# A change to a kernel

A Trainium2 kernel in raw Bass. Each change is traced through the code before it is run; then its result is given, and at the end why.

## The inputs

From the reference program:

~~~python
kernel_name = 'mk_dlrm_tower_d1_rec_r8_e9a13f'
~~~

The reference program's inputs, by name, type and shape:

~~~text
r_dense_features: float32 [2048, 128]
ids: int32 [2048, 26]
tbl_0: float32 [1000, 128]
tbl_1: float32 [12500, 128]
tbl_2: float32 [12500, 128]
tbl_3: float32 [12500, 128]
tbl_4: float32 [1000, 128]
tbl_5: float32 [1000, 128]
tbl_6: float32 [1000, 128]
tbl_7: float32 [125000, 128]
tbl_8: float32 [1000, 128]
tbl_9: float32 [12500, 128]
tbl_10: float32 [12500, 128]
tbl_11: float32 [1250, 128]
tbl_12: float32 [12500, 128]
tbl_13: float32 [1000, 128]
tbl_14: float32 [1000, 128]
tbl_15: float32 [12500, 128]
tbl_16: float32 [12500, 128]
tbl_17: float32 [1000, 128]
tbl_18: float32 [1250, 128]
tbl_19: float32 [12500, 128]
tbl_20: float32 [1000, 128]
tbl_21: float32 [1000, 128]
tbl_22: float32 [1250, 128]
tbl_23: float32 [1000, 128]
tbl_24: float32 [1250, 128]
tbl_25: float32 [1000, 128]
W_top1: float32 [479, 512]
b_top1: float32 [512]
W_top2: float32 [512, 256]
b_top2: float32 [256]
W_top3: float32 [256, 1]
~~~

## The kernel

This version passes the check below.

~~~python
import concourse.bass as bass
from concourse import mybir
from contextlib import ExitStack
def dlrm_tower_kernel(nc, dense, ids, gather_tables, ids_by_table, select_tables, w1, b1, w2, b2, w3, out):
    fp32 = mybir.dt.float32
    fp32r = mybir.dt.float32r
    i32 = mybir.dt.int32
    ALU = mybir.AluOpType
    ACT = mybir.ActivationFunctionType
    P = 128
    BATCH, D = dense.shape
    GATHERED = len(gather_tables)
    SELECTED = len(select_tables)
    RF = GATHERED + 1
    F = RF + SELECTED
    FC = F - 1
    HID1, HID2 = w2.shape
    QUADS = 4
    Q = P // QUADS
    HALVES = 4
    GROUP = HALVES * P
    GROUPS = BATCH // GROUP
    BATCHES = GROUPS + 1
    PAIRS = F * (F - 1) // 2
    ZC = 3
    ZK = PAIRS // ZC
    KC = ZC + 1
    M1, M2 = HID1 // P, HID2 // P
    BANK = 512
    PER = 4
    PAIR = 2 * P
    TB = -(-RF // PER)
    SB = -(-SELECTED // 2)
    PB = SB + 2 * TB
    TG = 2 * PB
    FB = 4
    TR = select_tables[0].shape[0]
    CHUNKS = 8
    TP = TR // CHUNKS
    UNIT = 2
    RING = 4
    UNITS = SELECTED * CHUNKS // UNIT
    NB = P // QUADS // 2
    ZB = -(-FC // PER)
    TO_COLUMNS = ZB
    DENSE = TO_COLUMNS + ZC
    LAYER_1 = DENSE + 1
    LAYER_2 = LAYER_1 + M1
    LAYER_3 = LAYER_2 + M2
    SG = LAYER_3 + 1
    assert SB == 4 and TG % FB == 0 and SG % 2 == 0 and 2 * UNITS % RING == 0
    pair_at = [g * (g - 1) // 2 for g in range(F)]
    ctx = ExitStack()
    with ctx:
        def sb(name, shape, dt):
            return ctx.enter_context(nc.sbuf_tensor(name, shape, dt))
        def sem(name):
            return ctx.enter_context(nc.semaphore(name))
        identity = sb("identity", [P, P], fp32)
        ids_sb = sb("ids_sb", [P, HALVES, GATHERED], i32)
        rows = sb("rows", [P, 2, RF, D], fp32)
        features = sb("features", [P, PAIR * F], fp32)
        gram = sb("gram", [P, FC, P], fp32)
        scratch = sb("scratch", [P, QUADS * PAIRS], fp32)
        pairs = scratch[:, :].rearrange("p (s z) -> p s z", s=QUADS)
        relu1 = scratch[:, 0:2 * GROUP].rearrange("p (a n) -> p a n", a=2)
        h2 = scratch[:, 0:M2 * GROUP].rearrange("p (m n) -> p m n", m=M2)
        STAGES = 3
        staging = [gram[:, 8 * i:8 * i + 8, :].rearrange("p a b -> p (a b)") for i in range(STAGES)]
        table_hi = sb("table_hi", [P, SELECTED, CHUNKS, D], fp32r)
        table_lo = sb("table_lo", [P, SELECTED, CHUNKS, D], fp32r)
        row_number_i = sb("row_number_i", [P, CHUNKS], i32)
        row_number = sb("row_number", [P, CHUNKS], fp32)
        ids_all = sb("ids_all", [P, SELECTED, PAIR], i32)
        one_hot = sb("one_hot", [P, RING, UNIT, PAIR], fp32r)
        dense_rows = sb("dense_rows", [P, HALVES, D], fp32)
        x_hi = sb("x_hi", [P, KC, GROUP], fp32r)
        x_lo = sb("x_lo", [P, KC, GROUP], fp32r)
        w1_hi = sb("w1_hi", [P, KC, HID1], fp32r)
        w1_lo = sb("w1_lo", [P, KC, HID1], fp32r)
        w2_hi = sb("w2_hi", [P, M1, HID2], fp32r)
        w2_lo = sb("w2_lo", [P, M1, HID2], fp32r)
        w3_sb = sb("w3_sb", [P, M2], fp32)
        b1_sb = sb("b1_sb", [P, M1], fp32)
        b2_sb = sb("b2_sb", [P, M2], fp32)
        h1_hi = sb("h1_hi", [P, M1, GROUP], fp32r)
        h1_lo = sb("h1_lo", [P, M1, GROUP], fp32r)
        y_sb = sb("y_sb", [1, GROUP], fp32)
        feat_ps = ctx.enter_context(nc.psum_tensor("feat_ps", [P, FB, BANK], fp32))
        gram_ps = ctx.enter_context(nc.psum_tensor("gram_ps", [P, 2, BANK], fp32))
        stage_ps = ctx.enter_context(nc.psum_tensor("stage_ps", [P, 2, BANK], fp32))
        ids_in = [sem(f"ids_in{h}") for h in range(HALVES)]
        dense_in = [sem(f"dense_in{s}") for s in range(2)]
        gathered = [[sem(f"gathered{s}_{k}") for k in range(TB)] for s in range(2)]
        gathers_begun = sem("gathers_begun")
        loads_begun = sem("loads_begun")
        dense_rows_in = sem("dense_rows_in")
        act_dma = sem("act_dma")
        weights_in = sem("weights_in")
        weights_hi = sem("weights_hi")
        weights_split = sem("weights_split")
        staged = [sem(f"staged{i}") for i in range(STAGES)]
        ids_all_in = sem("ids_all_in")
        row_number_written = sem("row_number_written")
        row_number_ready = sem("row_number_ready")
        one_hot_ready = sem("one_hot_ready")
        one_hot_used = sem("one_hot_used")
        identity_zero = sem("identity_zero")
        identity_ready = sem("identity_ready")
        gram_cleared = sem("gram_cleared")
        table_hi_ready = sem("table_hi_ready")
        table_split = sem("table_split")
        rows_transposed = sem("rows_transposed")
        feat_copied = [sem(f"feat_copied{b}") for b in range(FB)]
        gram_done = sem("gram_done")
        gram_copied = [sem(f"gram_copied{b}") for b in range(2)]
        stage_done = sem("stage_done")
        stage_copied = [sem(f"stage_copied{b}") for b in range(2)]
        x_hi_ready = sem("x_hi_ready")
        h1_hi_ready = sem("h1_hi_ready")
        h1_split = sem("h1_split")
        y_copied = sem("y_copied")
        block = ctx.enter_context(nc.Block())
        def wait(eng, semaphore, count):
            if not (isinstance(count, int) and count <= 0):
                eng.wait_ge(semaphore, count)
        def bank_features(k):
            return PER * k, min(RF, PER * (k + 1))
        def pair_steps(with_stages):
            t = [("table", x) for x in range(SELECTED)]
            n = ("next table", 0)
            r = [("rows", 0, k) for k in range(TB)]
            q = [("rows", 1, k) for k in range(TB)]
            g = [("gram", half, b) for half in range(2) for b in range(2)]
            s = [("stage", i) for i in range(SG)]
            if with_stages == "rest":
                return [t[0], r[0], t[1], s[13], r[1], t[2], r[2], t[3], s[14], r[3], t[4], r[4], t[5], s[15],
                        t[6], t[7], s[16], q[0], g[0], g[1],
                        q[1], s[17], q[2], q[3], q[4], n, g[2], g[3]]
            until_gram = [t[0], r[0], t[1], s[0], r[1], t[2], r[2], t[3], s[1], r[3], t[4], s[2], r[4], t[5], s[3],
                          t[6], s[4], t[7], s[5], s[6], q[0], g[0], g[1]]
            if with_stages == "all":
                return until_gram + [s[7], s[8], s[9], s[10], q[1], s[11], s[12], q[2], s[13], s[14],
                                     q[3], s[15], s[16], q[4], n, g[2], s[17], g[3]]
            return until_gram + [s[7], s[8], q[1], s[9], s[10], q[2], s[11], q[3], s[12], q[4], n, g[2], g[3]]
        opened = [step for step in pair_steps("none")
                  if step[0] == "rows" or (step[0] == "table" and step[1] % 2 == 0)]
        assert len(opened) == PB
        def selected_bank(j, x):
            return PB * j + opened.index(("table", x - x % 2))
        def row_bank(j, half, k):
            return PB * j + opened.index(("rows", half, k))
        weights_after = [("table", 4), ("table", 7), ("gram", 0, 1), ("gram", 1, 1)]
        by_vector = [(0, TB - 1), (1, 1), (1, 3)]
        features_by_feature = features[:, :].rearrange("p (b f) -> p f b", f=F)
        def batch_columns(B):
            if isinstance(B, int) and B == 0:
                return 0, P // 2
            if isinstance(B, int) and B == BATCHES - 1:
                return P // 2, P // 2
            return 0, P
        w1_pairs = w1[0:PAIRS, :].rearrange("(c k) n -> k c n", k=ZK)
        def scratch_as(parts, c, n):
            return scratch[0:parts, 0:c * n].rearrange("p (c n) -> p c n", c=c)
        weights = [(w1_pairs[:, 0:2, :], scratch_as(ZK, 2, HID1), w1_hi[0:ZK, 0:2, :], w1_lo[0:ZK, 0:2, :]),
                   (w1_pairs[:, 2:3, :], scratch_as(ZK, 1, HID1), w1_hi[0:ZK, 2:3, :], w1_lo[0:ZK, 2:3, :]),
                   (w1[PAIRS:PAIRS + D, :], scratch[:, 0:HID1], w1_hi[:, ZC, :], w1_lo[:, ZC, :]),
                   (w2.rearrange("(c k) n -> k c n", k=P), scratch_as(P, M1, HID2), w2_hi[:, :, :], w2_lo[:, :, :])]
        @block.sync
        def _(sp):
            def wait_apart(semaphore, count):
                wait(sp, semaphore, count)
                sp.sem_inc(loads_begun, 1)
            def load_half(G, h):
                r0 = G * GROUP + h * P
                wait_apart(rows_transposed, TB * (HALVES * G + h - 3))
                sp.dma_start(ids_sb[:, h, :], ids[bass.ds(r0, P), :]).then_inc(ids_in[h], 16)
                wait_apart(rows_transposed, TB * (HALVES * G + h - 2) + 1)
                sp.dma_start(rows[:, h % 2, 0, :], dense[bass.ds(r0, P), :]).then_inc(dense_in[h % 2], 16)
            def load_ids_all(G, j):
                r0 = G * GROUP + j * PAIR
                wait_apart(one_hot_ready, UNITS * (2 * G + j))
                sp.dma_start(ids_all[:, :, :],
                             ids_by_table[:, bass.ds(r0, PAIR)].partition_broadcast(P)
                             ).then_inc(ids_all_in, 16)
            def load_dense_rows(G, j):
                r0 = G * GROUP + j * PAIR
                wait_apart(stage_done, SG * (G - 1 + j) + DENSE + 1 if not isinstance(G, int) or G > 0 else 0)
                sp.dma_start(dense_rows[:, 2 * j:2 * j + 2, :],
                             dense[bass.ds(r0, PAIR), :].rearrange("(h p) d -> p h d", p=P)
                             ).then_inc(dense_rows_in, 16)
            def load_weights(n):
                wait(sp, weights_split, n)
                sp.dma_start(weights[n][1], weights[n][0]).then_inc(weights_in, 16)
            load_half(0, 0)
            for x in range(SELECTED):
                wait(sp, table_split, x - STAGES + 1)
                table = select_tables[x].rearrange("(p c) d -> p (c d)", c=CHUNKS)
                for p0, p1 in ((0, TP // 16 * 16), (TP // 16 * 16, TP)):
                    sp.dma_start(staging[x % STAGES][p0:p1, :], table[p0:p1, :]).then_inc(staged[x % STAGES], 16)
                if x == 0:
                    load_ids_all(0, 0)
                if x == 1:
                    load_half(0, 1)
                if x == 4:
                    load_half(0, 2)
            load_weights(0)
            load_weights(1)
            load_ids_all(0, 1)
            load_half(0, 3)
            load_weights(2)
            load_dense_rows(0, 0)
            load_weights(3)
            with sp.Fori(1, GROUPS) as G:
                load_half(G, 0)
                load_ids_all(G, 0)
                load_half(G, 1)
                load_dense_rows(G, 0)
                load_half(G, 2)
                load_ids_all(G, 1)
                load_dense_rows(G - 1, 1)
                load_half(G, 3)
            load_dense_rows(GROUPS - 1, 1)
        @block.gpsimd
        def _(pool):
            nc.gpsimd.memset(identity[:, :], 0.0).then_inc(identity_zero, 1)
            pool.wait_ge(identity_zero, 1)
            nc.gpsimd.affine_select(out=identity[:, :], in_=identity[:, :], compare_op=ALU.not_equal, fill=1.0,
                                    base=0, pattern=[[-1, P]], channel_multiplier=1).then_inc(identity_ready, 1)
            nc.gpsimd.iota(row_number_i[:, :], pattern=[[1, CHUNKS]], base=0, channel_multiplier=CHUNKS
                           ).then_inc(row_number_written, 1)
            def gathers(G):
                for h in range(HALVES):
                    pool.wait_ge(ids_in[h], 16 * G + 16)
                    for k in range(TB):
                        wait(pool, rows_transposed, TB * (HALVES * G + h - 2) + k + 1)
                        nc.gpsimd.sem_inc(gathers_begun, 1)
                        first, end = bank_features(k)
                        for f in range(max(first, 1), end):
                            nc.gpsimd.indirect_dma_start(
                                rows[:, h % 2, f, :], None, gather_tables[f - 1],
                                bass.IndirectOffsetOnAxis(ids_sb[:, h, f - 1:f], 0)
                            ).then_inc(gathered[h % 2][k], 16)
            gathers(0)
            with pool.Fori(1, GROUPS) as G:
                gathers(G)
        @block.tensor
        def _(pe):
            def transpose_rows(G, j, half, k):
                use = 2 * G + j + 1
                i = row_bank(j, half, k)
                first, end = bank_features(k)
                if k == 0:
                    pe.wait_ge(dense_in[half], 16 * use)
                pe.wait_ge(gathered[half][k], 16 * (end - max(first, 1)) * use)
                wait(pe, feat_copied[i % FB], TG // FB * G + i // FB)
                for f in range(first, end):
                    last = nc.tensor.transpose(feat_ps[:, i % FB, (f - first) * P:(f - first + 1) * P],
                                               rows[:, half, f, :], identity[:, :])
                last.then_inc(rows_transposed, 1)
            def select_feature(G, j, x):
                i = selected_bank(j, x)
                if x % 2 == 0:
                    wait(pe, feat_copied[i % FB], TG // FB * G + i // FB)
                if isinstance(G, int) and G == 0 and j == 0:
                    pe.wait_ge(table_split, x + 1)
                for c in range(CHUNKS):
                    u = UNITS * j + (x * CHUNKS + c) // UNIT
                    if c % UNIT == 0:
                        pe.wait_ge(one_hot_ready, 2 * UNITS * G + u + 1)
                    for table in (table_hi, table_lo):
                        last = nc.tensor.matmul(feat_ps[:, i % FB, (x % 2) * PAIR:(x % 2 + 1) * PAIR],
                                                table[0:TP, x, c, :], one_hot[0:TP, u % RING, c % UNIT, :],
                                                start=(c == 0 and table is table_hi),
                                                stop=(c == CHUNKS - 1 and table is table_lo))
                    if c % UNIT == UNIT - 1:
                        last.then_inc(one_hot_used, 1)
            def gram_matrices(G, j, half, b):
                h = 2 * j + half
                if b == 0:
                    needed = [row_bank(j, half, TB - 1)] + [selected_bank(j, x) for x in range(SELECTED)]
                    for r in range(FB):
                        pe.wait_ge(feat_copied[r], TG // FB * G + (max(needed) - r + FB) // FB)
                wait(pe, gram_copied[b], HALVES * G + h)
                for m in range(NB):
                    for s in range(QUADS):
                        at = (P * half + QUADS * (NB * b + m) + s) * F
                        last = nc.tensor.matmul(gram_ps[Q * s:Q * s + FC, b, m * FC:(m + 1) * FC],
                                                features[:, at:at + FC], features[:, at + 1:at + F],
                                                start=True, stop=True)
                last.then_inc(gram_done, 1)
            def stage_bank_free(B, i):
                wait(pe, stage_copied[i % 2], SG // 2 * B + i // 2)
            def pairs_to_rows(B, k):
                n0, N = batch_columns(B)
                if k == 0:
                    for b in range(2):
                        pe.wait_ge(gram_copied[b], HALVES * B + (2 if n0 == 0 else 0))
                stage_bank_free(B, k)
                for n, g in enumerate(range(1 + PER * k, min(F, 1 + PER * (k + 1)))):
                    last = nc.tensor.transpose(stage_ps[0:N, k % 2, n * P:(n + 1) * P], gram[:, g - 1, n0:n0 + N],
                                               identity[:, :])
                last.then_inc(stage_done, 1)
            def pairs_to_columns(B, c):
                n0, N = batch_columns(B)
                if c == 0:
                    for b in range(2):
                        pe.wait_ge(stage_copied[b], SG // 2 * B + (TO_COLUMNS + 1 - b) // 2)
                i = TO_COLUMNS + c
                stage_bank_free(B, i)
                for s in range(QUADS):
                    last = nc.tensor.transpose(stage_ps[0:ZK, i % 2, s * N:(s + 1) * N],
                                               pairs[0:N, s, c * ZK:(c + 1) * ZK], identity[0:N, 0:N])
                last.then_inc(stage_done, 1)
            def dense_to_columns(B):
                n0, N = batch_columns(B)
                pe.wait_ge(dense_rows_in, 16 * (2 * B + (1 if n0 == 0 else 0)))
                stage_bank_free(B, DENSE)
                for h in range(N // Q):
                    last = nc.tensor.transpose(stage_ps[:, DENSE % 2, h * P:(h + 1) * P],
                                               dense_rows[:, n0 // Q + h, :], identity[:, :])
                last.then_inc(stage_done, 1)
            def split_products(out, w_hi, w_lo, x_hi, x_lo, chunks, width, rows_of, wait_for_chunk):
                steps = [(c, w, x) for c in range(chunks) for w, x in ((w_hi, x_hi), (w_hi, x_lo), (w_lo, x_hi))]
                for n, (c, w, x) in enumerate(steps):
                    k = rows_of(c)
                    if n % 3 == 0:
                        wait_for_chunk(c)
                    last = nc.tensor.matmul(out, w(c, k), x[0:k, c, 0:width], start=(n == 0), stop=(n == len(steps) - 1))
                return last
            def layer_1(B, m):
                W = QUADS * batch_columns(B)[1]
                def wait_for_chunk(c):
                    if m == 0:
                        i = TO_COLUMNS + c
                        pe.wait_ge(stage_copied[i % 2], SG // 2 * B + i // 2 + 1)
                if isinstance(B, int) and B == 0 and m == 0:
                    pe.wait_ge(weights_split, len(weights))
                    pe.wait_ge(act_dma, 3 * 16)
                stage_bank_free(B, LAYER_1 + m)
                cols = slice(m * P, (m + 1) * P)
                split_products(stage_ps[:, (LAYER_1 + m) % 2, 0:W], lambda c, k: w1_hi[0:k, c, cols],
                               lambda c, k: w1_lo[0:k, c, cols], x_hi, x_lo, KC, W,
                               lambda c: ZK if c < ZC else D, wait_for_chunk).then_inc(stage_done, 1)
            def layer_2(B, m):
                W = QUADS * batch_columns(B)[1]
                def wait_for_chunk(c):
                    if m == 0:
                        pe.wait_ge(h1_split, M1 * B + c + 1)
                stage_bank_free(B, LAYER_2 + m)
                cols = slice(m * P, (m + 1) * P)
                split_products(stage_ps[:, (LAYER_2 + m) % 2, 0:W], lambda c, k: w2_hi[0:k, c, cols],
                               lambda c, k: w2_lo[0:k, c, cols], h1_hi, h1_lo, M1, W,
                               lambda c: P, wait_for_chunk).then_inc(stage_done, 1)
            def layer_3(B):
                W = QUADS * batch_columns(B)[1]
                stage_bank_free(B, LAYER_3)
                for m in range(M2):
                    i = LAYER_2 + m
                    pe.wait_ge(stage_copied[i % 2], SG // 2 * B + i // 2 + 1)
                    last = nc.tensor.matmul(stage_ps[0:1, LAYER_3 % 2, 0:W], w3_sb[:, m:m + 1], h2[:, m, 0:W],
                                            start=(m == 0), stop=(m == M2 - 1))
                last.then_inc(stage_done, 1)
            def stage(B, i):
                if i < TO_COLUMNS:
                    pairs_to_rows(B, i)
                elif i < DENSE:
                    pairs_to_columns(B, i - TO_COLUMNS)
                elif i == DENSE:
                    dense_to_columns(B)
                elif i < LAYER_2:
                    layer_1(B, i - LAYER_1)
                elif i < LAYER_3:
                    layer_2(B, i - LAYER_2)
                else:
                    layer_3(B)
            def pair(G, j, with_stages, B, last=False):
                for kind, *at in pair_steps(with_stages):
                    if kind == "table":
                        if at[0] > 0:
                            select_feature(G, j, *at)
                    elif kind == "next table":
                        if not last:
                            select_feature(G, j + 1, *at)
                    elif kind == "rows":
                        transpose_rows(G, j, *at)
                    elif kind == "gram":
                        gram_matrices(G, j, *at)
                    elif with_stages != "none":
                        stage(B, *at)
            pe.wait_ge(identity_ready, 1)
            pe.wait_ge(gram_cleared, 1)
            select_feature(0, 0, 0)
            pair(0, 0, "none", None)
            pair(0, 1, "all", 0)
            pair(1, 0, "none", None)
            with pe.Fori(1, GROUPS - 1) as B:
                pair(B, 1, "first", B)
                pair(B + 1, 0, "rest", B)
            pair(GROUPS - 1, 1, "first", GROUPS - 1, last=True)
            for i in range(LAYER_1 + 2, SG):
                stage(GROUPS - 1, i)
            for i in range(SG):
                stage(GROUPS, i)
        def copy_rows(eng, copy, G, j, half, k):
            i = row_bank(j, half, k)
            h = 2 * j + half
            first, end = bank_features(k)
            eng.wait_ge(rows_transposed, TB * (HALVES * G + h) + k + 1)
            wait(eng, gram_done, 2 * (HALVES * G + h - 1))
            copy(features_by_feature[:, first:end, half * P:(half + 1) * P],
                 feat_ps[:, i % FB, 0:(end - first) * P].rearrange("p (f b) -> p f b", b=P)
                 ).then_inc(feat_copied[i % FB], 1)
        def copy_gram(eng, copy, b, G, j, half):
            h = 2 * j + half
            eng.wait_ge(gram_done, 2 * HALVES * G + 2 * h + b + 1)
            wait(eng, stage_done, SG * (G - 1 + j) + ZB if not isinstance(G, int) or G > 0 else 0)
            n0 = h * Q + b * NB
            copy(gram[:, :, n0:n0 + NB], gram_ps[:, b, 0:NB * FC].rearrange("p (n g) -> p g n", g=FC)
                 ).then_inc(gram_copied[b], 1)
        def copy_pair_rows(eng, copy, B, k):
            N = batch_columns(B)[1]
            eng.wait_ge(stage_done, SG * B + k + 1)
            for n, g in enumerate(range(1 + PER * k, min(F, 1 + PER * (k + 1)))):
                last = copy(pairs[0:N, :, pair_at[g]:pair_at[g] + g],
                            stage_ps[0:N, k % 2, n * P:(n + 1) * P].rearrange("p (s f) -> p s f", f=Q)[:, :, 0:g])
            last.then_inc(stage_copied[k % 2], 1)
        @block.scalar
        def _(act):
            def copy(dst, src):
                return nc.scalar.copy(dst, src)
            def high_x(B, c):
                W = QUADS * batch_columns(B)[1]
                act.wait_ge(stage_done, SG * B + TO_COLUMNS + c + 1)
                if c < ZC:
                    nc.scalar.copy(x_hi[0:ZK, c, 0:W], stage_ps[0:ZK, (TO_COLUMNS + c) % 2, 0:W]
                                   ).then_inc(x_hi_ready, 1)
                else:
                    nc.scalar.copy(x_hi[:, ZC, 0:W].rearrange("p (s n) -> p s n", s=QUADS),
                                   stage_ps[:, DENSE % 2, 0:W].rearrange("p (n s) -> p s n", s=QUADS)
                                   ).then_inc(x_hi_ready, 1)
            def relu_1(B, m):
                W = QUADS * batch_columns(B)[1]
                i = LAYER_1 + m
                act.wait_ge(stage_done, SG * B + i + 1)
                if m >= 2:
                    act.wait_ge(h1_split, M1 * B + m - 1)
                nc.scalar.activation(relu1[:, m % 2, 0:W], stage_ps[:, i % 2, 0:W], ACT.Relu,
                                     bias=b1_sb[:, m:m + 1]).then_inc(stage_copied[i % 2], 1)
            def relu_2(B, m):
                W = QUADS * batch_columns(B)[1]
                i = LAYER_2 + m
                act.wait_ge(stage_done, SG * B + i + 1)
                nc.scalar.activation(h2[:, m, 0:W], stage_ps[:, i % 2, 0:W], ACT.Relu,
                                     bias=b2_sb[:, m:m + 1]).then_inc(stage_copied[i % 2], 1)
            def store_y(B):
                n0, N = batch_columns(B)
                W = QUADS * N
                act.wait_ge(stage_done, SG * B + LAYER_3 + 1)
                act.wait_ge(act_dma, 16 * (2 * B - 1) + 3 * 16 if not isinstance(B, int) or B > 0 else 3 * 16)
                nc.scalar.copy(y_sb[0:1, 0:W].rearrange("p (n s) -> p s n", s=QUADS),
                               stage_ps[0:1, LAYER_3 % 2, 0:W].rearrange("p (s n) -> p s n", s=QUADS)
                               ).then_inc(stage_copied[LAYER_3 % 2], 1)
                act.wait_ge(stage_copied[LAYER_3 % 2], SG // 2 * B + SG // 2)
                for n in range(n0, n0 + N, P // 2):
                    r0 = B * GROUP if n == 0 else B * GROUP - PAIR
                    act.dma_start(out[bass.ds(r0, PAIR), :].rearrange("(o n) i -> o (n i)", o=1),
                                  y_sb[:, QUADS * (n - n0):QUADS * (n - n0) + PAIR]).then_inc(act_dma, 16)
            def copy_selected(G, j, x):
                i = selected_bank(j, x)
                n = x % 2 + 1
                act.wait_ge(one_hot_used, 2 * UNITS * G + UNITS * j + (x + 1) * CHUNKS // UNIT)
                wait(act, gram_done, 2 * (HALVES * G + 2 * j))
                nc.scalar.copy(features_by_feature[:, RF + x + 1 - n:RF + x + 1, :],
                               feat_ps[:, i % FB, 0:n * PAIR].rearrange("p (f b) -> p f b", b=PAIR)
                               ).then_inc(feat_copied[i % FB], 1)
            def high_table(x):
                act.wait_ge(staged[x % STAGES], 2 * 16 * (x // STAGES + 1))
                nc.scalar.copy(table_hi[0:TP, x, :, :].rearrange("p c d -> p (c d)"), staging[x % STAGES][0:TP, :]
                               ).then_inc(table_hi_ready, 1)
            def high_weights(n):
                act.wait_ge(weights_in, 16 * n + 16)
                nc.scalar.copy(weights[n][2], weights[n][1]).then_inc(weights_hi, 1)
            def stage(B, i):
                if i < TO_COLUMNS:
                    if i % 2 == 0:
                        if isinstance(B, int) and B == 0 and i == 0:
                            act.wait_ge(weights_split, len(weights))
                        copy_pair_rows(act, copy, B, i)
                elif i < LAYER_1:
                    high_x(B, i - TO_COLUMNS)
                elif i < LAYER_2:
                    relu_1(B, i - LAYER_1)
                elif i < LAYER_3:
                    relu_2(B, i - LAYER_2)
                else:
                    store_y(B)
            def pair(G, j, with_stages, B, first=False):
                for kind, *at in pair_steps(with_stages):
                    if kind == "table":
                        x, = at
                        if x % 2 == 1 or x == SELECTED - 1:
                            copy_selected(G, j, x)
                        if first and x + 2 < SELECTED:
                            high_table(x + 2)
                    elif kind == "rows":
                        if tuple(at) not in by_vector:
                            copy_rows(act, copy, G, j, *at)
                    elif kind == "gram":
                        half, b = at
                        if b == 0:
                            if first and half == 0:
                                act.wait_ge(table_split, SELECTED)
                            copy_gram(act, copy, 0, G, j, half)
                    elif kind == "stage" and with_stages != "none":
                        stage(B, *at)
                    if first and (kind, *at) in weights_after:
                        high_weights(weights_after.index((kind, *at)))
            high_table(0)
            high_table(1)
            act.dma_start(b1_sb[:, :], b1.rearrange("(m p) -> p m", p=P), allow_slow_non_contiguous=True).then_inc(act_dma, 16)
            act.dma_start(b2_sb[:, :], b2.rearrange("(m p) -> p m", p=P), allow_slow_non_contiguous=True).then_inc(act_dma, 16)
            act.dma_start(w3_sb[:, :], w3.rearrange("(m p) o -> p (m o)", p=P), allow_slow_non_contiguous=True).then_inc(act_dma, 16)
            pair(0, 0, "none", None, first=True)
            pair(0, 1, "all", 0)
            pair(1, 0, "none", None)
            with act.Fori(1, GROUPS - 1) as B:
                pair(B, 1, "first", B)
                pair(B + 1, 0, "rest", B)
            pair(GROUPS - 1, 1, "first", GROUPS - 1)
            for i in range(LAYER_1 + 2, SG):
                stage(GROUPS - 1, i)
            for i in range(SG):
                stage(GROUPS, i)
            act.wait_ge(act_dma, 16 * 2 * GROUPS + 3 * 16)
        @block.vector
        def _(dve):
            def copy(dst, src):
                return nc.vector.tensor_copy(dst, src)
            def low_part(lo, whole, hi):
                return nc.vector.tensor_tensor(lo, whole, hi.bitcast(fp32), ALU.subtract)
            def low_x(B, c):
                W = QUADS * batch_columns(B)[1]
                dve.wait_ge(x_hi_ready, KC * B + c + 1)
                if c < ZC:
                    low_part(x_lo[0:ZK, c, 0:W], stage_ps[0:ZK, (TO_COLUMNS + c) % 2, 0:W], x_hi[0:ZK, c, 0:W]
                             ).then_inc(stage_copied[(TO_COLUMNS + c) % 2], 1)
                else:
                    low_part(x_lo[:, ZC, 0:W].rearrange("p (s n) -> p s n", s=QUADS),
                             stage_ps[:, DENSE % 2, 0:W].rearrange("p (n s) -> p s n", s=QUADS),
                             x_hi[:, ZC, 0:W].rearrange("p (s n) -> p s n", s=QUADS)
                             ).then_inc(stage_copied[DENSE % 2], 1)
            def split_h1(B, m):
                W = QUADS * batch_columns(B)[1]
                i = LAYER_1 + m
                dve.wait_ge(stage_copied[i % 2], SG // 2 * B + i // 2 + 1)
                nc.vector.tensor_copy(h1_hi[:, m, 0:W], relu1[:, m % 2, 0:W]).then_inc(h1_hi_ready, 1)
                dve.wait_ge(h1_hi_ready, M1 * B + m + 1)
                low_part(h1_lo[:, m, 0:W], relu1[:, m % 2, 0:W], h1_hi[:, m, 0:W]).then_inc(h1_split, 1)
            def write_one_hot(G, j, x):
                for v in range(x * CHUNKS // UNIT, (x + 1) * CHUNKS // UNIT):
                    u = UNITS * j + v
                    if v == 0:
                        dve.wait_ge(ids_all_in, 16 * (2 * G + j + 1))
                    wait(dve, one_hot_used, 2 * UNITS * G + u - RING + 1)
                    for c in range(UNIT):
                        chunk = (v * UNIT + c) % CHUNKS
                        last = nc.vector.tensor_scalar(one_hot[0:TP, u % RING, c, :], ids_all[0:TP, x, :],
                                                       row_number[0:TP, chunk:chunk + 1], None, ALU.is_equal)
                    last.then_inc(one_hot_ready, 1)
            def low_table(x):
                dve.wait_ge(table_hi_ready, x + 1)
                low_part(table_lo[0:TP, x, :, :].rearrange("p c d -> p (c d)"), staging[x % STAGES][0:TP, :],
                         table_hi[0:TP, x, :, :].rearrange("p c d -> p (c d)")).then_inc(table_split, 1)
            def low_weights(n):
                dve.wait_ge(weights_hi, n + 1)
                low_part(weights[n][3], weights[n][1], weights[n][2]).then_inc(weights_split, 1)
            def stage(B, i):
                if i < TO_COLUMNS:
                    if i % 2 == 1:
                        copy_pair_rows(dve, copy, B, i)
                elif i < LAYER_1:
                    low_x(B, i - TO_COLUMNS)
                elif i < LAYER_2:
                    split_h1(B, i - LAYER_1)
            def vector_steps(with_stages):
                t = [("table", x) for x in range(SELECTED)]
                n = [("next table", x) for x in range(2)]
                r = [("rows", 0, k) for k in range(TB)]
                q = [("rows", 1, k) for k in range(TB)]
                g = [("gram", half, b) for half in range(2) for b in range(2)]
                s = [("stage", i) for i in range(SG)]
                if with_stages == "rest":
                    return [t[2], t[3], s[13], t[4], t[5], s[14], t[6], r[4], t[7], n[0], g[1],
                            q[1], q[3], n[1], g[3]]
                until_gram = [t[2], t[3], t[4], s[1], t[5], r[4], t[6], s[3], t[7], s[5], n[0], g[1]]
                if with_stages == "all":
                    return until_gram + [s[7], s[8], s[9], s[10], q[1], s[11], s[12], s[13], s[14],
                                         q[3], n[1], g[3]]
                return until_gram + [s[7], s[8], q[1], s[9], s[10], s[11], q[3], s[12], n[1], g[3]]
            def pair(G, j, with_stages, B, first=False, last=False):
                for kind, *at in vector_steps(with_stages):
                    if kind == "table":
                        if first:
                            low_table(*at)
                        write_one_hot(G, j, *at)
                    elif kind == "next table":
                        if not last:
                            write_one_hot(G, j + 1, *at)
                    elif kind == "rows":
                        assert tuple(at) in by_vector
                        copy_rows(dve, copy, G, j, *at)
                    elif kind == "gram":
                        half, b = at
                        copy_gram(dve, copy, b, G, j, half)
                    elif with_stages != "none":
                        stage(B, *at)
                    if first and (kind, *at) in weights_after:
                        low_weights(weights_after.index((kind, *at)))
            nc.vector.memset(gram_ps[:, :, :], 0.0).then_inc(gram_cleared, 1)
            dve.wait_ge(row_number_written, 1)
            nc.vector.tensor_copy(row_number[:, :], row_number_i[:, :]).then_inc(row_number_ready, 1)
            dve.wait_ge(row_number_ready, 1)
            for x in range(2):
                low_table(x)
                write_one_hot(0, 0, x)
            pair(0, 0, "none", None, first=True)
            pair(0, 1, "all", 0)
            pair(1, 0, "none", None)
            with dve.Fori(1, GROUPS - 1) as B:
                pair(B, 1, "first", B)
                pair(B + 1, 0, "rest", B)
            pair(GROUPS - 1, 1, "first", GROUPS - 1, last=True)
            for i in range(LAYER_1 + 2, SG):
                stage(GROUPS - 1, i)
            for i in range(SG):
                stage(GROUPS, i)
SELECT_TABLES, SELECT_ROWS = 8, 1000
def kernel(**inputs):
    import numpy as _np
    import concourse.bacc as _bacc
    from concourse import mybir as _mybir
    from concourse.bass_utils import run_bass_kernel_spmd as _run
    nc = _bacc.Bacc("TRN2", target_bir_lowering=False, num_devices=1)
    n_tables = sum(name.startswith("tbl_") for name in inputs)
    small = [t for t in range(n_tables) if inputs[f"tbl_{t}"].shape[0] == SELECT_ROWS]
    selected = small[:SELECT_TABLES]
    gathered = [t for t in range(n_tables) if t not in selected]
    feature = [0] + [t + 1 for t in gathered + selected]
    n = len(feature)
    order = []
    for g in range(n):
        for f in range(g):
            a, b = sorted((feature[f], feature[g]))
            order.append(a * n - a * (a + 1) // 2 + b - a - 1)
    w1 = _np.ascontiguousarray(inputs["W_top1"])
    order = _np.array(order + list(range(len(order), w1.shape[0])))
    arrays = {}
    def give(name, a):
        a = _np.ascontiguousarray(a)
        arrays[f"in_{name}"] = a
        return nc.dram_tensor(f"in_{name}", a.shape, _mybir.dt.from_np(a.dtype), kind="ExternalInput").ap()
    all_ids = _np.ascontiguousarray(inputs["ids"])
    dense = give("dense", inputs["r_dense_features"])
    ids = give("ids", all_ids[:, gathered])
    ids_by_table = give("ids_by_table", all_ids[:, selected].T)
    gather_tables = [give(f"tbl_{t}", inputs[f"tbl_{t}"]) for t in gathered]
    select_tables = [give(f"tbl_{t}", inputs[f"tbl_{t}"]) for t in selected]
    w1 = give("w1", w1[order])
    b1, w2, b2, w3 = (give(n, inputs[n]) for n in ("b_top1", "W_top2", "b_top2", "W_top3"))
    out = nc.dram_tensor("out_y", (all_ids.shape[0], 1), _mybir.dt.float32, kind="ExternalOutput").ap()
    dlrm_tower_kernel(nc, dense, ids, gather_tables, ids_by_table, select_tables, w1, b1, w2, b2, w3, out)
    r = _run(nc, [arrays], core_ids=[0])
    return r.results[0]["out_y"]
~~~

## The check

Each version is built for the chip and then run in the instruction-level simulator with its race detector on. The run must end, and the outputs must be finite and agree with the reference within bounds. A version can fail by a data race, a semaphore race, a deadlock, NaN or inf, wrong values, a read of memory that it has not written, or a refusal by the build. The simulator fills memory that was never written with NaN and refuses most reads of bytes that still belong to an earlier tile.

## Change 1, to the kernel above

~~~diff
--- before.py
+++ after.py
@@ -137,12 +137,12 @@
                 return [t[0], r[0], t[1], s[13], r[1], t[2], r[2], t[3], s[14], r[3], t[4], r[4], t[5], s[15],
                         t[6], t[7], s[16], q[0], g[0], g[1],
                         q[1], s[17], q[2], q[3], q[4], n, g[2], g[3]]
-            until_gram = [t[0], r[0], t[1], s[0], r[1], t[2], r[2], t[3], s[1], r[3], t[4], s[2], r[4], t[5], s[3],
-                          t[6], s[4], t[7], s[5], s[6], q[0], g[0], g[1]]
+            until_gram = [t[0], r[0], t[1], s[0], r[1], s[1], t[2], s[2], r[2], t[3], s[3], r[3], t[4], s[4],
+                          r[4], s[5], t[5], s[6], t[6], s[7], t[7], s[8], q[0], s[9], g[0], s[10], g[1]]
             if with_stages == "all":
-                return until_gram + [s[7], s[8], s[9], s[10], q[1], s[11], s[12], q[2], s[13], s[14],
+                return until_gram + [q[1], s[11], s[12], q[2], s[13], s[14],
                                      q[3], s[15], s[16], q[4], n, g[2], s[17], g[3]]
-            return until_gram + [s[7], s[8], q[1], s[9], s[10], q[2], s[11], q[3], s[12], q[4], n, g[2], g[3]]
+            return until_gram + [q[1], s[11], q[2], s[12], q[3], q[4], n, g[2], g[3]]
         opened = [step for step in pair_steps("none")
                   if step[0] == "rows" or (step[0] == "table" and step[1] % 2 == 0)]
         assert len(opened) == PB
@@ -593,11 +593,12 @@
                 if with_stages == "rest":
                     return [t[2], t[3], s[13], t[4], t[5], s[14], t[6], r[4], t[7], n[0], g[1],
                             q[1], q[3], n[1], g[3]]
-                until_gram = [t[2], t[3], t[4], s[1], t[5], r[4], t[6], s[3], t[7], s[5], n[0], g[1]]
+                until_gram = [t[2], s[1], t[3], t[4], s[3], t[5], r[4], s[5], t[6], t[7], s[7], s[8], s[9], n[0],
+                              s[10], g[1]]
                 if with_stages == "all":
-                    return until_gram + [s[7], s[8], s[9], s[10], q[1], s[11], s[12], s[13], s[14],
+                    return until_gram + [q[1], s[11], s[12], s[13], s[14],
                                          q[3], n[1], g[3]]
-                return until_gram + [s[7], s[8], q[1], s[9], s[10], s[11], q[3], s[12], n[1], g[3]]
+                return until_gram + [q[1], s[11], q[3], s[12], n[1], g[3]]
             def pair(G, j, with_stages, B, first=False, last=False):
                 for kind, *at in vector_steps(with_stages):
                     if kind == "table":
~~~

### Trace

1. The diff, hunk by hunk.
- `pair_steps`, shared by TensorE and ScalarE, and by `opened`: stages s0 to s10 are spread singly between the t, r and q0/g steps. Touches `stage_ps`, `stage_copied`, `stage_done`, `feat_ps` banks through `opened`.
- The two tails lose s7 to s10; "all" keeps s11 to s17, "first" keeps s11, s12.
- `vector_steps`: s1, s3, s5 and s7 to s10 move; the tails lose s7 to s10. Touches `pairs`, `x_lo`, `one_hot`, `stage_copied`.

2. Constants. The lists name r[0..4] and `assert len(opened) == PB` holds, so TB=5 and PB=14. With s[17] last, SG=18. ZC=3 and `i < LAYER_1` at s11 (the tail resumes at `LAYER_1 + 2` = 13) give TO_COLUMNS=7, DENSE=10, layer 1 at 11 to 14, layer 2 at 15 and 16, layer 3 at 17. UNITS=32, four units per table, RING=4.

3. Did a bank number move? `opened` filters rows and even tables from `pair_steps("none")`. New order: t0, r0, r1, t2, r2, r3, t4, r4, t6, q0, q1, q2, q3, q4, thus i=0..13. The old list gives the same, and "rest" issues them in that order too. Bank use i waits for the copy of i-4. Closed by `opened` itself.

4. Is every stage issued once on every engine? TensorE and ScalarE: s0 to s10, then 11, 12 ("first") or 11 to 17 ("all"). VectorE needs s1, s3, s5 and 7 to 14: new prefix s1, s3, s5, s7, s8, s9, s10; tails 11, 12 or 11 to 14. Complete, each in rising order. In "none" the non-stage order is unchanged on both lists, so `weights_after` and `high_table`/`low_table` positions stay as they were.

5. Can the first part lock? For pair (B,1):
- TensorE: r0, t1, s0, r1, s1, t2, s2, r2, t3, s3, r3.
- ScalarE: r0, t1, s0, r1, s2, r2, t3, r3.
- VectorE: t2, s1, t3, t4, s3.

VectorE t2 waits `one_hot_used` up to u-3, which is table 1's use; TensorE t1 consumes units written by n1 in the preceding pair. TensorE s1 needs `stage_copied[1]` at 9B, met by s17 of batch B-1, and it precedes TensorE t2. So VectorE t2 finishes, then s1 copies. TensorE t2 uses bank i=3, freed by the previous q4 on ScalarE. TensorE s2 needs s0 copied, which ScalarE does before s2. r2 (i=4) needs the t0/t1 copy, which ScalarE does before s0. TensorE t3 needs VectorE t3, just behind s1. TensorE s3 needs the s1 copy. No cycle.

6. Middle part.
- TensorE: t4, s4, r4, s5, t5, s6, t6, s7, t7, s8.
- VectorE: t4, s3, t5, r4, s5, t6, t7, s7.
- ScalarE: t3, r3, s4, t5, s6, s7, t7, s8.

VectorE t4 waits only on table 3's use, and s3 is already issued on TensorE. TensorE s4 needs the ScalarE s2 copy; r4 (i=7) needs the t2/t3 copy at ScalarE t3. TensorE s5 needs VectorE s3, ahead of VectorE t5. VectorE r4 and s5 need TensorE r4 and s5, both before TensorE t5, and t5's units were written before them. TensorE s6 needs ScalarE s4. TensorE t6 needs VectorE t6, which needs t5's use. Closed.

7. s7 to s9 read all of `pairs`: are s0 to s6 copied? The wait is `SG // 2 * B + (TO_COLUMNS + 1 - b) // 2`: bank 0 at 9B+4 (s0, s2, s4, s6), bank 1 at 9B+3 (s1, s3, s5). ScalarE s6 precedes its s7 and follows TensorE s6; VectorE s5 precedes its t6. Both counts are reached without needing s7.

8. s7 on VectorE sits after t7. t7's writes need only table 6's use, and TensorE t6 precedes s7. ScalarE s7 comes before its t7, so `x_hi_ready` reaches 4B+1. TensorE t7 does not depend on VectorE s7, and s8 needs bank 0 at 9B+4. TensorE q0 (i=9) needs r3 copied. s9 needs bank 1 at 9B+4, which is VectorE s7. ScalarE then does t7, s8, q0, s9; VectorE s8 and s9 follow. g0 needs banks up to i=8: the t6/t7 copy is ScalarE t7, r4 is VectorE. All precede.

9. n0 before s10 on VectorE: can it stall s10? n0 waits `ids_all_in` for the next pair. The load (B+1,0) waits `one_hot_ready` at 32(2B+2), VectorE t7, after `load_half(B+1, 0)`, which waits `rows_transposed` at 5(4B+2)+1, that is r0 of this pair. Neither asks for s10. TensorE s10 needs s8's copy, before n0. ScalarE s10 follows its g0 copy; TensorE g0 precedes s10. TensorE g1 needs only older `gram_copied[1]`; VectorE g1 follows. Closed.

10. s10 on TensorE moved ahead of q1: is `dense_rows` there? It waits 16(2B+1). The sync engine issues `load_dense_rows(B-1, 1)` behind waits on the previous batch's stage and on pair (B,0) one-hot, before `load_half(B, 3)`, which q0 needs anyway. For B=0 the first load comes behind `weights_split` 2, met inside pair (0,0). Could the shared semaphore pass early? The Trainium skill (DMA page) warns that two DMAs on one semaphore can fill each other's count, but 16(2B+1) is the full total, and the next load (B+1,0) waits `SG*B + 11`, after s10. Closed.

11. Tails. "first": s11 needs bank 1 at 9B+5 (s9) and the chunk counts through s10, all from VectorE before its q1. q1 (i=10) needs the t4/t5 copy. s12 needs bank 0 at 9B+6, s10's copy. VectorE q3 precedes s12; TensorE q3 needs ScalarE t7's copy. n (i=14) needs VectorE q1. g2 needs q1, q2, q3 and q4, none held by s13. "all" keeps its former tail, and its s11 wait on four `weights_split` was met at the end of pair (0,0).

12. Races from earlier writes. `pairs` aliases `relu1` and `h2`: writer s1 waits `stage_done` at 18B+2, which follows s17 of B-1, whose operands required every relu and split. ScalarE `relu_1` writes scratch after s11 is done, hence after s7 to s9 read it. `gram` columns: `copy_gram` waits 18B+7, and s6 still precedes g0. `x_hi` chunk writes follow s7's `stage_done`, after layer 1 of B-1. `stage_copied` has increments from two engines, but `stage_bank_free` makes the s_i copy precede s_(i+2), so each count has one meaning.

13. PSUM: stage transposes now fall between table groups, yet every group in `feat_ps` closes within one `select_feature`, and `stage_ps` is separate banks. ScalarE and VectorE reads of one stage bank in `low_x` are ordered by `x_hi_ready`. The PSUM page's collision rule, bank by quadrant, is respected.

14. Last batch: `pair(GROUPS - 1, 1, "first", ..., last=True)` skips n0 and n1 on VectorE and n on TensorE, and the drain resumes at s13, matching the tail. Batch GROUPS is untouched.

15. Weighing: no fault found. The riskiest new access is s7 reading `pairs` between t6 and t7, closed by the two-bank `stage_copied` wait; the riskiest order is VectorE n0 ahead of s10, closed by `load_ids_all` needing only t7's one-hots. The forecast is a pass.

Verdict before the run: it passes the check (chance of passing: 93 in 100).

### Result

The version failed with a data race.

~~~text
RaceCondition: Single-core race (core 0)
WRITE(scratch) without proper synchronization with prior op READ(scratch) which is DVE instruction #99, but this WRITE is only synchronized with DVE instructions through #98.
Prior Instruction I-5342 : DVE TensorTensor wait:S[weights_hi]>=4 out=[dt.float32r@w2_lo_set:[[1024, 128], [1, 1024]]] in=[dt.float32@scratch_set:[[1404, 128], [1, 1024]], dt.float32@w2_hi_set:[[1024, 128], [1, 1024]]] op=AluOpType.subtract  update:S[weights_split]++1
Current Instruction I-5356 : DVE TensorCopy wait:S[stage_done]>=2 out=[dt.float32@scratch_set+10:[[1404, 64], [351, 4], [1, 5]]] in=[dt.float32@stage_ps_set+512:[[1024, 64], [32, 4], [1, 5]]] 
~~~

## Trying a fix

The message sets a prior DVE read of `scratch`, #99, which waits `weights_hi` for 4, against s1's DVE write into `pairs`. `low_weights(3)` ends pair (0,0); its `weights[3][1]` and `pairs` share `scratch`. s1 waits only `stage_done` 2. Before the change, t4 preceded s1: its `one_hot_used` waits counted uses of units that t3 wrote after the read, so the read was covered. Now only t2 precedes s1. Its waits cover units 4 to 7 of the pair, table 1's, which n[1] wrote before `low_weights(3)`. Moving `s[1]` up in `vector_steps` set this off. A repair must order the read's completion before s1, as ScalarE's s0 does with `weights_split`. The same wait on VectorE keeps the new order and covers s3 and s5.

~~~diff
--- before.py
+++ after.py
@@ -579,4 +579,6 @@
                 if i < TO_COLUMNS:
                     if i % 2 == 1:
+                        if isinstance(B, int) and B == 0 and i == 1:
+                            dve.wait_ge(weights_split, len(weights))
                         copy_pair_rows(dve, copy, B, i)
                 elif i < LAYER_1:
~~~

The count 4 on `weights_split` arrives only when all four low parts have finished reading `scratch`, so s1 of batch 0 can no longer overtake the last. VectorE issued that instruction earlier and it needs nothing from s1, so the wait cannot lock. Later batches reach s1 through `stage_done` after s17, which follows every `h1_split`. The remaining risk is another ordering that the old positions of s7 to s10 supplied; their semaphore chains appear complete, so a pass is likely. Chance of passing: 91 in 100.

The patched version passed the check.

The run confirms that one wait on `weights_split` for batch 0 clears the race, with every moved stage kept; the patched version was not run on a chip. The patch supplies the order that the detector asks for; by the code and the pages only the check needed it. The forecast's "can no longer overtake the last" is too strong: VectorE's queue is strict FIFO, so s1 could not start ahead before either.

## Why change 1 failed

The detector's rule decides, as the message puts it: a VectorE write must be synchronized with an earlier VectorE instruction's read of the same bytes, even though both are on one engine. Besides t4's waits, TensorE's own order protected the passing kernel: its s1 followed t2 and t3, whose `one_hot_ready` waits cover VectorE work after the read. So the move in `vector_steps`, which the fix names alone, did not uncover the read by itself; the move of `s[1]` ahead of `t[2]` in `pair_steps` was needed too.

A chip is likely unharmed (not run): eight `tensor_scalar` instructions sit between, and the Trainium skill's TensorE page gives VectorE a strict FIFO.

On a chip. Only the checker objects to this; by the code and the pages no harm to the result on a chip follows (not run).

The trace in hindsight. Step 12 went wrong. It says "`pairs` aliases `relu1` and `h2`" and closes on s17 of batch B-1. It left out the third alias, `scratch_as(...)` in `weights`, and for B=0 there is no earlier s17. Step 15's "no fault found" rests on that step and falls with it.

The printed code showed it: ScalarE's `stage` has `if isinstance(B, int) and B == 0 and i == 0:` followed by `act.wait_ge(weights_split, len(weights))`, while VectorE's had none before the patched version. The question to ask was what ordered VectorE's first `copy_pair_rows` after `low_weights(3)`.

Step 11's remark that the wait on four `weights_split` "was met at the end of pair (0,0)" serves TensorE's s11 only and orders nothing for VectorE s1. Step 5 noted that TensorE s1 precedes t2 but used it only against deadlock.

To carry over. When a stage is moved earlier in hand-synchronized code, list every alias of the buffer it writes, including first-trip staging, and recompute which earlier accesses its wait, and the waits before it on its engine, still cover. Under this race detector that includes reads issued by the same VectorE.
